# A change to a kernel

A Trainium2 kernel in Tile. Each change is traced through the code before it is run; then its result is given, and at the end why.

## The inputs

From the reference program:

~~~python
kernel_name = 'mk_adaln_ffn_d2_seqx_r8_230b3b'
~~~

The reference program's inputs, by name, type and shape:

~~~text
x: float32 [8, 256, 128]
itok_B_0_2: int32 [8]
itok_B_0_8: int32 [8]
L0_cond_W1: float32 [128, 32]
L0_cond_b1: float32 [32]
L0_cond_v: float32 [32]
L0_ffn_gate_weight: float32 [8, 128]
L0_ffn_w1: float32 [8, 512, 128]
L0_ffn_b1: float32 [8, 512]
L0_ffn_w2: float32 [8, 128, 512]
L0_ffn_b2: float32 [8, 128]
L1_cond_W1: float32 [10, 128, 32]
L1_cond_b1: float32 [10, 32]
L1_cond_W2: float32 [10, 32, 128]
L1_cond_b2: float32 [10, 128]
L1_cond_gamma: float32 [10, 128]
L1_cond_beta: float32 [10, 128]
L1_ffn_gate_w: float32 [128, 8]
L1_ffn_w1: float32 [8, 128, 512]
L1_ffn_b1: float32 [8, 512]
L1_ffn_w2: float32 [8, 512, 128]
L1_ffn_b2: float32 [8, 128]
L1_ffn_gamma: float32 [128]
L1_ffn_beta: float32 [128]
~~~

## The kernel

This version passes the check below. Parts that the changes do not touch are left out, as marked.

~~~python
import itertools
from collections import deque
from contextlib import ExitStack
import concourse.bass as bass
import concourse.tile as tile
from concourse import mybir
from concourse.masks import make_identity
from concourse._compat import with_exitstack
F32 = mybir.dt.float32
I32 = mybir.dt.int32
BF16 = mybir.dt.bfloat16
AF = mybir.ActivationFunctionType
# ... lines 13 to 15 left out
SP, PE, DVE = mybir.EngineType.SP, mybir.EngineType.PE, mybir.EngineType.DVE
ACT, POOL = mybir.EngineType.Activation, mybir.EngineType.Pool
PSUM = bass.MemoryType.PSUM
DRAM = bass.MemoryType.DRAM
B, S, D = 8, 256, 128
P = 128
NT = B * S // P
NG = 4
GT = NT // NG
GN = GT * P
UNITS = [(0, 0, 4), (1, 0, 4), (2, 0, 4), (3, 0, 2), (3, 2, 2)]
NU = len(UNITS)
SLOTS = {2: 17, 3: 21, 4: 39}
E, HC = 8, 4
A = 32
LANE = 64
NL = 10
KTH = 4 * 128 * 6 - 1
NEG = -1.0e30
LN_EPS = 1.0e-5
NSCR = 15
RCAP = NT * P
ROWS = E * RCAP
ROW_BITS = 15
RW = D + 2
NSLOT = SLOTS[NU - 1]
SURE = 36
EARLY = 6
FIRST = 3
CLASSES = 3
SETTLED = max(SLOTS[NU - 2] + E, 4 * EARLY + E - 1)
SETTLED_FIRST = max(SLOTS[NU - 2] + E, 4 * FIRST + E - 1)
PLACED = SURE - 5
LATE = B - EARLY
assert PLACED >= SETTLED and LATE * 2 == GT
# ... lines 51 to 57 stand in the diff
FORWARD = 3
PRIMED = 3
AHEAD = 2
TOGETHER = 4
C_W1 = 0
C_G0 = C_W1 + A
C_G1 = C_G0 + E
C_B10 = C_G1 + E
C_B20 = C_B10 + E * HC
C_B11 = C_B20 + E
C_B21 = C_B11 + E * HC
C_LG = C_B21 + E
# ... lines 70 to 75 stand in the diff
    return (b, b + 1) if nt == GT else (b, b)
@with_exitstack
def tile_adaln_ffn_d2(ctx: ExitStack, tc: tile.TileContext, x, ptype, lang, cols, b1v,
                      w10, w20, w11d, w21d, lw1, lw2, lgb, out):
    nc = tc.nc
    xv = x.rearrange("(g b) (p u) d -> g b p u d", b=2, u=2)
    const = ctx.enter_context(tc.tile_pool(name="const", bufs=1))
    first = ctx.enter_context(tc.tile_pool(name="first", bufs=E))
    keep = ctx.enter_context(tc.tile_pool(name="keep", bufs=NG))
    work = ctx.enter_context(tc.tile_pool(name="work", bufs=2))
    small = ctx.enter_context(tc.tile_pool(name="small", bufs=4))
    dram = ctx.enter_context(tc.tile_pool(name="dram", bufs=1, space=DRAM))
    psb = ctx.enter_context(tc.tile_pool(name="psb", bufs=4, space=PSUM))
    psy = ctx.enter_context(tc.tile_pool(name="psy", bufs=2, space=PSUM))
    pss = ctx.enter_context(tc.tile_pool(name="pss", bufs=2, space=PSUM))
    xg, xp = [], []
    for g in range(NG):
        xg.append(keep.tile([P, GT, XW], F32, tag="xg", name=f"xg{g}"))
        xp.append(work.tile([P, 2, S], F32, tag="scr", name=f"xp{g}", bufs=NSCR))
    ptb = const.tile([P, B], I32, name="ptb")
    lgi = const.tile([P, B], I32, name="lgi")
    col = const.tile([P, NCOL], F32, name="col")
    bva = const.tile([A, 2], F32, name="bva")
    ident = const.tile([P, P], F32, name="ident")
    beginning = ExitStack()
    beginning.enter_context(tc.manual_schedule(engines={PE, DVE, ACT, POOL}))
    ones = const.tile([P, P], F32, name="ones")
    nc.vector.memset(ones, 1.0)
    make_identity(nc, ident)
    used = const.tile([P, E], F32, name="used")
    nc.vector.memset(used, 0.0)
    nc.gpsimd.dma_start(out=col, in_=cols)
    nc.gpsimd.dma_start(out=ptb, in_=ptype.partition_broadcast(P))
    for g in range(NG - 1):
        for i, queue in enumerate((nc.sync, nc.scalar)):
# ... lines 111 to 113 left out
    nc.sync.dma_start(out=lgi, in_=lang.partition_broadcast(P))
    for g in range(NG):
        for i in range(2):
            nc.sync.dma_start(out=xg[g][:, 2 * i:2 * i + 2, :D], in_=xv[g, i])
    w10s, w20s = [], []
    for e in range(E):
        t = first.tile([P, HC * P], F32, tag="w1", name=f"w10_{e}")
        nc.sync.dma_start(out=t, in_=w10[e])
        w10s.append(t)
        t = first.tile([P, HC, D], F32, tag="w2", name=f"w20_{e}")
        nc.sync.dma_start(out=t, in_=w20[e])
        w20s.append(t)
    for g in range(NG):
        nc.gpsimd.memset(xg[g][:, :, XW - 1:], 1.0)
    of_tile = const.tile([P, 2, 2], F32, name="of_tile")
    nc.gpsimd.memset(of_tile, 1.0)
    for sign, last in ((1, 0), (-1, A - 1)):
        nc.gpsimd.affine_select(out=of_tile, in_=of_tile, pattern=[[-sign * A, 2], [-2 * sign * A, 2]],
                                compare_op=ALU.is_ge, fill=0.0, base=last, channel_multiplier=sign)
    hide = work.tile([P, HC, GN], F32, tag="hT", name="hide")[:, :3, :]
    nc.vector.memset(hide, 0.0)
    for i, (sign, keeps) in enumerate(((-1, ALU.is_ge), (1, ALU.is_ge), (1, ALU.not_equal))):
        nc.gpsimd.affine_select(out=hide[:, i, :], in_=hide[:, i, :],
                                pattern=[[sign, 2], [-sign, 2], [-2 * sign, P]], compare_op=keeps, fill=NEG,
                                base=0, channel_multiplier=2 * sign)
    at_home = const.tile([P, B], F32, name="at_home")
    nc.gpsimd.memset(at_home, NEG)
    nc.gpsimd.affine_select(out=at_home, in_=at_home, pattern=[[-A, NG], [-1, 2]], compare_op=ALU.is_equal, fill=0.0,
                            base=0, channel_multiplier=1)
    jrow = const.tile([P, 2], F32, name="jrow")
    nc.gpsimd.iota(jrow, pattern=[[1, 2]], base=0, channel_multiplier=2,
                   allow_small_or_imprecise_dtypes=True)
    ptf = const.tile([P, B], F32, name="ptf")
    nc.gpsimd.tensor_copy(ptf, ptb)
    e0 = const.tile([P, B], F32, name="e0")
    nc.gpsimd.tensor_scalar(e0, ptf, 0.0, None, ALU.is_equal)
    e1 = const.tile([P, B], F32, name="e1")
    nc.gpsimd.tensor_scalar(e1, ptf, 1.0, None, ALU.is_equal)
    kind = const.tile([P, B], I32, name="kind")
# ... lines 153 to 174 stand in the diff
    def scratch(name):
        return work.tile([P, 2, S], F32, tag="scr", name=name, bufs=NSCR)
    front = work.tile([P, HC, GN], F32, tag="hT", name="front").rearrange("p c n -> p (c n)")
# ... lines 178 to 183 stand in the diff
            nc.tensor.matmul(idle[:, :rhs.shape[1]], lhsT=weights, rhs=rhs, start=True, stop=True)
    pass_time(6, ones, ones)
    vw = small.tile([P, 2, A], F32, tag="sl", name="vw", bufs=1)
    nc.vector.memset(vw, 0.0)
    bv = const.tile([P, 2], F32, name="bv")
    def turned_tokens(g):
        tp = psb.tile([P, GT, P], F32, tag="big", name=f"xTp{g}")
        for t in range(GT):
            nc.tensor.transpose(tp[:, t, :], xp[g][:, t // 2, t % 2 * P:(t % 2 + 1) * P], ident)
        xT[g] = keep.tile([P, GN], F32, tag="xT", name=f"xT{g}")
        (nc.scalar.copy if g < NG - 1 else nc.vector.tensor_copy)(xT[g], tp.rearrange("p t d -> p (t d)"))
    units, inner, gps = {}, {}, {}
    def products(g):
        units[g] = psb.tile([P, P], F32, tag="big", name=f"units{g}")
        for t in range(GT):
            nc.tensor.matmul(units[g][t * A:(t + 1) * A, :], lhsT=col[:, C_W1:C_W1 + A],
                             rhs=xT[g][:, t * P:(t + 1) * P], start=True, stop=True)
    def bent(g):
        inner[g] = const.tile([P, P], F32, name=f"inner{g}")
        nc.scalar.activation(inner[g], units[g], AF.Tanh, bias=bv[:, 0:1])
    gates_at, gates_of = {}, {}
    def gate_logits(g):
        gates_at[g] = psb.tile([P, P], F32, tag="big", name=f"g0p{g}")
        for t in range(GT):
            nc.tensor.matmul(gates_at[g][t * A:(t + 1) * A, :], lhsT=col[:, C_G0:C_G0 + A],
                             rhs=xT[g][:, t * P:(t + 1) * P], start=True, stop=True)
    def gates_down(g):
        gates_of[g] = work.tile([P, P], F32, tag="gT", name=f"g0s{g}")
        nc.scalar.copy(gates_of[g], gates_at[g])
    def gates_turned(g, space):
        gates_at[g] = space[0].tile([P, GT, A], F32, tag=space[1], name=f"g0t{g}")
        nc.tensor.transpose(gates_at[g].rearrange("p t c -> p (t c)"), gates_of[g], ident)
    def taken(g):
        nc.scalar.copy(xg[g][:, :, D:D + E], gates_at[g][:, :, :E])
    sp = pss.tile([P, S], F32, tag="sm", name="scp")
    def scores(groups):
        for u in range(2):
            for g in groups:
                nc.tensor.matmul(sp[g * A:(g + 1) * A, :].rearrange("b (p u) -> b p u", u=2)[:, :, u],
# ... lines 223 to 228 left out
    for t in range(GT):
        nc.tensor.matmul(bvp[t * A:(t + 1) * A, :], lhsT=ident[:A, :A], rhs=bva, start=True, stop=True)
    nc.vector.tensor_copy(bv, bvp)
    nc.vector.tensor_scalar(vw[:, :, :2], of_tile, bv[:, 1:2], None, ALU.mult)
# ... lines 233 to 246 left out
    for i, flag in enumerate((e0, e1)):
        own = small.tile([P, B], F32, tag="own", name=f"own{i}", bufs=2)
        nc.vector.tensor_tensor(own, flag, at_home, ALU.mult)
        nc.vector.tensor_reduce(out8[:, i:i + 1], own, AX.X, ALU.add)
    nc.vector.tensor_tensor(out8[:, 2:3], out8[:, 0:1], out8[:, 1:2], ALU.add)
    apart = nc.vector.tensor_scalar(out8[:, 2:3], out8[:, 2:3], -1.0, NEG, ALU.mult, ALU.add)
    cnt = const.tile([P, 2, B], F32, name="cnt")
    def places(jt):
        c1 = small.tile([P, 2], F32, tag="c1", name=f"c1_{jt}")
        nc.vector.tensor_scalar(c1[:, 0:1], jrow[:, jt:jt + 1], float(2 - S), None, ALU.add)
        nc.vector.tensor_scalar(c1[:, 1:2], jrow[:, jt:jt + 1], -1.0, 1.0, ALU.mult, ALU.add)
        nc.vector.tensor_scalar(cnt[:, jt, :], e0, c1[:, 0:1], float(S - 1), ALU.mult, ALU.add)
        nc.vector.scalar_tensor_tensor(cnt[:, jt, :], e1, c1[:, 1:2], cnt[:, jt, :], ALU.mult, ALU.add)
    def table(b):
        return nc.values_load(kind[0:1, b:b + 1], engines=(DVE,), min_val=0, max_val=2,
                              skip_runtime_bounds_check_because="2 - 2 e0 - e1, of flags")
# ... lines 263 to 284 left out
    tops = [psb.tile([P, S], F32, tag="big", name="top0"), pss.tile([P, S], F32, tag="sm", name="top1")]
    idle = pss.tile([P, GN], F32, tag="sm", name="idle2")
    for g in range(1, NG):
        pair = psb.tile([P, 2, S], F32, tag="big", name=f"tops{g}")
# ... lines 289 to 298 left out
    def probs(b):
        g, i = b // 2, b % 2
        m = scratch(f"probs{b}")
        at = tables.pop(b) if b in tables else table(b)
# ... lines 303 to 316 left out
    def scaled(b):
# ... lines 318 to 322 left out
        nc.vector.tensor_tensor(pooled[b], pp[:, :, :D], rs.unsqueeze(2).to_broadcast([P, 2, D]), ALU.mult)
        nc.vector.tensor_tensor(logit.rearrange("p e t -> p t e")[:, 2 * b:2 * b + 2, :], pp[:, :, D:D + E],
                                rs.unsqueeze(2).to_broadcast([P, 2, E]), ALU.mult)
    def turned(g, space):
        tp = space[0].tile([P, GT, P], F32, tag=space[1], name=f"poolTp{g}")
        for t in range(GT):
            nc.tensor.transpose(tp[:, t, :], pooled[2 * g + t // 2][:, t % 2, :], ident)
        poolT[g] = keep.tile([P, GN], F32, tag="poolT", name=f"poolT{g}")
        nc.vector.tensor_copy(poolT[g], tp.rearrange("p t d -> p (t d)"))
        done.add(("pool", g))
    for b in range(B):
# ... lines 334 to 336 left out
    BIG, Y, SM = (psb, "big"), (psy, "y"), (pss, "sm")
# ... lines 338 to 345 left out
    turned(0, SM)
# ... lines 347 to 349 left out
    def poolings():
# ... lines 351 to 353 left out
        yield
        yield
        for g in range(1, NG):
            turned(g, SM)
            yield
            yield
# ... lines 360 to 363 left out
    nc.gpsimd.iota(rank, pattern=[[-1, E]], base=E, channel_multiplier=0,
# ... lines 365 to 367 left out
    nc.gpsimd.affine_select(out=tri, in_=tri, pattern=[[1, P]], compare_op=ALU.is_gt, fill=0.0,
                            base=0, channel_multiplier=-1)
# ... lines 370 to 372 left out
    nc.gpsimd.iota(eoff, pattern=[[RCAP, E]], base=0, channel_multiplier=0,
                   allow_small_or_imprecise_dtypes=True)
    dest = const.tile([P, 2, NT], I32, name="dest")
    nc.gpsimd.iota(dest.rearrange("p s (n t) -> p s n t", t=2), pattern=[[1, 2], [4 * P, B], [2, 2]], base=0,
                   channel_multiplier=4)
    full = const.tile([P, NT], F32, name="full")
    nc.gpsimd.iota(full, pattern=[[P, NT]], base=P, channel_multiplier=0,
                   allow_small_or_imprecise_dtypes=True)
    begun = const.tile([P, NT], F32, name="begun")
    nc.gpsimd.iota(begun, pattern=[[P, NT]], base=1, channel_multiplier=0,
# ... lines 383 to 385 left out
    nc.gpsimd.affine_select(out=upto, in_=upto, pattern=[[1, E], [-1, E]], compare_op=ALU.is_ge, fill=0.0,
                            base=0, channel_multiplier=0)
    kth = const.tile([P, NSLOT], F32, name="kth")
    nc.gpsimd.iota(kth, pattern=[[1, NSLOT]], base=0, channel_multiplier=0,
                   allow_small_or_imprecise_dtypes=True)
    empty = work.tile([P, GT, RW], F32, tag="zr", name="empty", bufs=4)
    nc.gpsimd.memset(empty, 0.0)
    steps = const.tile([P, SEARCH + 1, 3], I32, name="steps")
    nc.gpsimd.memset(steps, 0)
    half = SEARCH - 2
    nc.gpsimd.tensor_copy(steps[:, half + 1, :], kth[:, 1:4])
    nc.gpsimd.tensor_scalar(steps[:, half, :], kth[:, 1:4], 2.0, None, ALU.mult)
    known = 1
    while known < half + 1:
        n = min(known, half + 1 - known)
        nc.gpsimd.tensor_scalar(steps[:, half + 1 - known - n:half + 1 - known, :], steps[:, half + 1 - n:half + 1, :],
                                float(4 ** known), None, ALU.mult)
# ... lines 403 to 412 stand in the diff
    b2r = const.tile([E, P], F32, name="b2r")
    nc.vector.tensor_copy(b2r, b2p)
    def rows_to_dram(src, n, name):
        tp = pss.tile([P, P], F32, tag="sm", name=f"gTp_{name}")
        nc.tensor.transpose(tp[:n, :], src, ident)
        ts = work.tile([P, P], F32, tag="gT", name=f"gT_{name}")
        nc.vector.tensor_copy(ts[:n, :], tp[:n, :])
        d = dram.tile([n, P], F32, name=f"gd_{name}")
        nc.gpsimd.dma_start(out=d, in_=ts[:n, :])
        return d
    def threshold():
        lflat = logit.rearrange("p e t -> p (e t)")
        def below(values, name):
            n = values.shape[1]
            c = small.tile([P, 3], BF16, tag="kc", name=f"kc_{name}")
            for i in range(n):
                flags = small.tile([P, P], BF16, tag="flags", name=f"fl_{name}_{i}", bufs=2)
# ... lines 430 to 432 left out
            tot = pss.tile([P, 3], F32, tag="sm", name=f"kt_{name}")
# ... lines 434 to 437 left out
        nc.vector.tensor_scalar(found, tot, float(KTH), -1.0, ALU.is_gt, ALU.mult)
        for k, low in enumerate((*range(29, 0, -2), 0)):
# ... lines 440 to 442 left out
            for _ in range(SEARCH_GAP if k else 0):
                yield
            tot = below(trial.bitcast(F32), str(low))
            ok = small.tile([P, 3], F32, tag="ok", name=f"ok_{low}")[:, :n]
            up = small.tile([P, 1], F32, tag="up", name=f"up_{low}")
            nc.vector.tensor_scalar(ok, tot, float(KTH), None, ALU.is_le, ALU.add, accum_out=up)
            bits = small.tile([P, 1], I32, tag="bits", name=f"bits_{low}")
            nc.vector.tensor_scalar(bits, up, float(1 << low), None, ALU.mult)
            after = small.tile([P, 1], I32, tag="found", name=f"found_{low}")
            nc.vector.tensor_tensor(after, found, bits, ALU.bitwise_xor)
            found = after
        gate = const.tile([P, P], F32, name="gate")
        nc.vector.scalar_tensor_tensor(gate, lflat, found.bitcast(F32), lflat, ALU.is_ge, ALU.mult)
# ... lines 456 to 467 stand in the diff
            st = small.tile([P, 6], F32, tag="st", name=f"st_{name}_{t}")
            nc.vector.bn_stats(st, src[:, t, :])
            nc.vector.bn_aggr(mv[:, t, :], st)
            if t % 2:
                yield
        ve = small.tile([P, GT], F32, tag="ve", name=f"ve_{name}")[:, :nt]
        nc.vector.tensor_scalar(ve, mv[:, :nt, 1], LN_EPS, None, ALU.add)
# ... lines 475 to 489 stand in the diff
        nt = v.shape[1]
        mx = small.tile([P, GT], F32, tag="mx", name=f"mx_{name}")[:, :nt]
        nc.vector.tensor_reduce(mx, v, AX.X, ALU.max)
        s = small.tile([P, GT, E], F32, tag="s", name=f"s_{name}")[:, :nt, :]
        nc.vector.tensor_tensor(s, v, over_experts(mx), ALU.is_equal)
        nc.vector.tensor_tensor(s, s, rank.unsqueeze(1).to_broadcast([P, nt, E]), ALU.mult)
        ms = small.tile([P, GT], F32, tag="ms", name=f"ms_{name}")[:, :nt]
        nc.vector.tensor_reduce(ms, s, AX.X, ALU.max)
        oh = small.tile([P, GT, E], F32, tag="oh", name=f"oh_{name}")[:, :nt, :]
        nc.vector.tensor_tensor(oh, s, over_experts(ms), ALU.is_equal)
# ... lines 500 to 502 left out
    last, lists, scatters, tiles = [None], {}, [], []
# ... lines 504 to 511 left out
    nc.sync.dma_start(out=b2all.rearrange("p e d -> p (e d)"),
                      in_=b2d.rearrange("e d -> (e d)").partition_broadcast(P))
    for n in range(EARLY, B):
        nc.sync.dma_start(out=ys[n * 4 * P:(n + 1) * 4 * P, :].rearrange("(p t) d -> p t d", t=GT), in_=empty[:, :, :D])
    rows = xs.rearrange("(p m t) c -> p m (t c)", p=P, t=GT)
    nc.sync.dma_start(out=rows, in_=empty.rearrange("p t c -> p (t c)").unsqueeze(1).to_broadcast(list(rows.shape)))
    def cumulated(f, name):
        shape = [P, CLASSES, E, E]
        c3 = small.tile(shape, F32, tag="c3", name=f"c3_{name}", bufs=1)
        nc.vector.tensor_tensor(c3, upto.unsqueeze(1).to_broadcast(shape), f.unsqueeze(2).to_broadcast(shape), ALU.mult)
        cf = small.tile([P, CLASSES, E], F32, tag="cf", name=f"cf_{name}", bufs=2)
# ... lines 523 to 526 left out
    def tiles_of(counts, edges, name, f=None):
        c2 = small.tile([P, E, NT], F32, tag="c2", name=f"c2_{name}", bufs=1)
        nc.vector.tensor_tensor(c2, counts.unsqueeze(2).to_broadcast([P, E, NT]),
                                edges.unsqueeze(1).to_broadcast([P, E, NT]), ALU.is_ge)
        if f is None:
            f = small.tile([P, E], F32, tag="f", name=f"nf_{name}", bufs=2)
        nc.vector.tensor_reduce(f, c2, AX.X, ALU.add)
        return f
    def listed(f, cf, first, k0, k1, name, skip=0):
        n, ne, counted = k1 - k0, CLASSES * E, kth[:, skip:skip + k1 - k0]
        shape = [P, n, ne]
        past = small.tile(shape, F32, tag="past", name=f"past_{name}", bufs=1)
        nc.vector.tensor_tensor(past, counted.unsqueeze(2).to_broadcast(shape),
                                cf.rearrange("p i e -> p (i e)").unsqueeze(1).to_broadcast(shape), ALU.is_ge)
        ek = small.tile([P, n], F32, tag="ek", name=f"ek_{name}", bufs=1)
        nc.vector.tensor_reduce(ek, past, AX.X, ALU.add)
        for i in range(1, CLASSES):
            nc.vector.scalar_tensor_tensor(ek, past[:, :, i * E - 1], -float(E), ek, ALU.mult, ALU.add)
        step = small.tile([P, ne], F32, tag="step", name=f"step_{name}", bufs=1)
        fl = first.rearrange("p i e -> p (i e)")
        nc.vector.tensor_tensor(step[:, :ne - 1], fl[:, :ne - 1], fl[:, 1:], ALU.subtract)
        nc.vector.tensor_copy(step[:, ne - 1:], fl[:, ne - 1:])
        nc.vector.tensor_tensor(step, step, f.rearrange("p i e -> p (i e)"), ALU.add)
        nc.vector.tensor_tensor(past, past, step.unsqueeze(1).to_broadcast(shape), ALU.mult)
        row = small.tile([P, n], F32, tag="row", name=f"row_{name}", bufs=1)
        nc.vector.tensor_reduce(row, past, AX.X, ALU.add)
        nc.vector.tensor_tensor(row, counted, row, ALU.subtract)
        nc.vector.tensor_scalar(row, row, fl[:, 0:1], None, ALU.add)
        nc.vector.tensor_scalar(row, row, float(P), None, ALU.mult)
        nc.vector.scalar_tensor_tensor(row, ek, float(RCAP), row, ALU.mult, ALU.add)
        nc.vector.tensor_scalar(row, row, float(ROWS), None, ALU.min)
        nc.vector.tensor_scalar(ek, ek, float(E - 1), None, ALU.min)
        rows = const.tile([P, 2, n], I32, name=f"rows_{name}")
        nc.vector.scalar_tensor_tensor(rows[:, 0, :], ek, float(1 << ROW_BITS), row, ALU.mult, ALU.add)
        nc.vector.tensor_copy(rows[:, 1, :], ek)
        return rows
    def adapt(u, acc):
        g, o, nt = UNITS[u]
        n, t0 = nt * P, g * GT + o
        batches = range(t0 // 2, (t0 + nt) // 2)
        x2T = work.tile([P, GN], F32, tag="x2T", name=f"x2T{u}")[:, :n]
# ... lines 568 to 651 stand in the diff
        nc.vector.scalar_tensor_tensor(rest, oh1, NEG, lg, ALU.mult, ALU.add)
        oh2, l2 = top_one(rest, f"q{u}")
        yield
# ... lines 655 to 662 stand in the diff
        if u:
            nc.vector.tensor_copy(sofar[:, 0, :], last[0])
        else:
            nc.vector.memset(sofar[:, 0, :], 0.0)
# ... lines 667 to 674 stand in the diff
        nc.tensor.matmul(flat[:, :nt * E], lhsT=tri, rhs=sel.rearrange("p t e -> p (t e)"), start=False, stop=True)
        for s in range(2):
            nc.vector.tensor_scalar(zr[s][:, :, D + 1], th, 0.5 - s, 0.5, ALU.mult, ALU.add)
        yield
        at = small.tile([P, GT, E], F32, tag="at", name=f"at_{u}")[:, :nt, :]
        nc.vector.tensor_tensor(at, kp[:, :nt, :], eoff.unsqueeze(1).to_broadcast([P, nt, E]), ALU.add)
        if u in SLOTS:
            counts = small.tile([P, E], F32, tag="counts", name=f"counts{u}", bufs=2)
            nc.vector.tensor_copy(counts, kp[:, nt, :])
        for i, n0 in enumerate((FIRST, EARLY)):
            if t0 < 2 * n0 <= t0 + nt:
                some = small.tile([P, E], F32, tag="some", name=f"some{i}", bufs=1)
                nc.vector.tensor_copy(some, kp[:, 2 * n0 - t0, :])
                tiles_of(some, begun, f"some{i}", holding[:, i, :])
        for s, oh in enumerate((oh1, oh2)):
            wh = small.tile([P, GT, E], F32, tag="s", name=f"wh{u}_{s}")[:, :nt, :]
            nc.vector.tensor_tensor(wh, oh, at, ALU.mult)
            pos = small.tile([P, GT], I32, tag="pos", name=f"pos{u}_{s}")[:, :nt]
            with nc.allow_low_precision("whole numbers below 2 ** 24"):
                nc.vector.tensor_reduce(pos, wh, AX.X, ALU.add)
            for t in range(nt):
                move = nc.gpsimd.indirect_dma_start(
                    out=xs, out_offset=bass.IndirectOffsetOnAxis(ap=pos[:, t:t + 1], axis=0),
                    in_=zr[s][:, t, :], in_offset=None)
                tc.declare_no_dep(move.ins, group="scattered", reason="no two tokens share a row")
                tc.add_to_no_dep_group("scattered", move.ins)
                scatters.append((u, move.ins.name))
                tc.add_to_no_dep_group(f"scattered {u}", move.ins)
                for v in range(u):
                    if v in SLOTS:
                        tc.declare_no_dep(move.ins, group=f"loads {v}", reason="full tiles get no more rows")
            yield
        if u in SLOTS:
            k0, k1 = SLOTS.get(u - 1, 0), SLOTS[u]
            f = tiles_of(counts, begun if u == NU - 1 else full, str(u))
            at2, f2, new = (small.tile([P, CLASSES, E], F32, tag=t, name=f"{t}{u}", bufs=1) for t in ("at2", "f2", "new"))
            known = [P, CLASSES - 1, E]
            nc.vector.tensor_copy(at2[:, 0, :], used)
            nc.vector.tensor_tensor(at2[:, 1:, :], f.unsqueeze(1).to_broadcast(known), holding, ALU.min)
            nc.vector.tensor_tensor(at2[:, 1:, :], at2[:, 1:, :], used.unsqueeze(1).to_broadcast(known), ALU.max)
            nc.vector.tensor_tensor(f2[:, :CLASSES - 1, :], at2[:, 1:, :], at2[:, :CLASSES - 1, :], ALU.subtract)
            nc.vector.tensor_tensor(f2[:, CLASSES - 1, :], f, at2[:, CLASSES - 1, :], ALU.subtract)
            cf = cumulated(f2, str(u))
            lists[u] = listed(f2, cf, at2, k0, min(k1, SURE), str(u))
            if u == NU - 1:
                total = const.tile([P, 1], I32, name="total")
                nc.vector.tensor_copy(total, cf[:, CLASSES - 1, E - 1:])
                tiles.append(total)
                lists[NU] = listed(f2, cf, at2, SURE, k1, "rest", SURE - k0)
            if u < NU - 1:
                nc.vector.tensor_tensor(new, cf, f2, ALU.subtract)
                nc.vector.tensor_scalar(new, new, -1.0, float(k1 - k0), ALU.mult, ALU.add)
# ... lines 727 to 730 left out
    behind = deque()
    waiting = deque()
    def run(key, steps):
        yield from steps
        done.add(key)
    ready = itertools.count(-GATES_GAP)
    gates0 = []
    def pump():
        if gd0:
            n = next(ready)
            if not n:
                gates0.append(gd0[0])
            if waiting and n >= 0 and n % DRAIN == 0:
                waiting.popleft()()
        if behind:
            if next(behind[0], done) is done:
                behind.popleft()
# ... lines 748 to 750 left out
    def layer(name, act, sources, w1s, w2s, cb1, cb2, gates, before, then, early):
        accs, missing = {}, [E] * NU
        def accumulate(u, e, y, bias):
            g, o, nt = UNITS[u]
# ... lines 755 to 770 left out
        def second(u, e, hT):
# ... lines 772 to 781 left out
            else:
                y = scratch(f"y_{name}{u}_{e}").rearrange("p a b -> p (a b)")[:, :n]
                nc.scalar.activation(y, yp, AF.Identity, bias=b2)
                waiting.append(lambda u=u, e=e, y=y: accumulate(u, e, y, None))
        due = deque()
        for u, (g, o, nt) in enumerate(UNITS):
            n = nt * P
            finished((before, g))
            for e in range(E):
                hT = work.tile([P, HC, GN], F32, tag="hT", name=f"hT_{name}{u}_{e}")[:, :, :n]
                for c in range(HC):
                    hp = psb.tile([P, GN], F32, tag="big", name=f"hp_{name}{u}_{e}_{c}")[:, :n]
# ... lines 794 to 809 left out
    def expert(k, *engines):
        rows, i = slot(k)
        return nc.values_load(rows[0:1, 1, i:i + 1], engines=engines, min_val=0, max_val=E - 1,
                              skip_runtime_bounds_check_because="at most E - 1, a sum of flags")
    weights = {}
    def first_products(k):
        rows, i = slot(k)
        both = nc.values_load(rows[0:1, 0, i:i + 1], engines=(SP,), min_val=0, max_val=((E - 1) << ROW_BITS) + ROWS,
                              skip_runtime_bounds_check_because="at most E - 1, and at most ROWS")
        at = (both & ((1 << ROW_BITS) - 1)).with_bounds(min_val=0, max_val=ROWS)
# ... lines 820 to 823 left out
    def fetch(k):
# ... lines 825 to 828 left out
        at, wt = weights.pop(k)
        xt = work.tile([P, RW], F32, tag="xt", name=f"xt{k}", bufs=LEAD + 2 * AHEAD + 6)
        move = nc.sync.dma_start(out=xt, in_=xs[bass.ds(at, P), :])
        for v, name in scatters if k in (0, *SLOTS.values()) else ():
            if v <= u:
                tc.add_manual_dep(move.ins, name, SYNC, reason="rows of full tiles")
# ... lines 835 to 839 left out
    def number(k, engine):
        if (k, engine) not in numbers:
            rows, i = slot(k)
            n = min(TOGETHER, (SLOTS[listing(k)] if k >= SURE else min(SLOTS[listing(k)], SURE)) - k)
            _, some = nc.values_load_multi_w_load_instructions(
                rows[0:1, 1, i:i + n], engines=(engine,), min_val=0, max_val=E - 1,
                skip_runtime_bounds_check_because="at most E - 1, a sum of flags")
# ... lines 847 to 850 left out
        tp = pss.tile([P, P], F32, tag="sm", name=f"xtp{k}")
# ... lines 852 to 857 left out
    def hidden(k, xt, wt, xc):
        hp = psb.tile([P, HC, P], F32, tag="big", name=f"hps{k}")
# ... lines 860 to 868 left out
    def output(k, xt, hT, b2):
        ek = expert(k, PE)
        yp = psy.tile([P, D], F32, tag="y", name=f"yps{k}")
        for c in range(HC):
            nc.tensor.matmul(yp, lhsT=hT[:, c, :], rhs=w21[:, bass.ds(ek, 1), c * D:(c + 1) * D],
                             start=(c == 0), stop=(c == HC - 1))
        yt = first.tile([P, HC, D], F32, tag="w2", name=f"yt{k}")[:, 0, :]
        nc.vector.scalar_tensor_tensor(yt, yp, xt[:, D + 1:D + 2], b2, ALU.mult, ALU.add)
        if k >= PLACED:
            return k, yt
        move = nc.gpsimd.indirect_dma_start(
            out=ys, out_offset=bass.IndirectOffsetOnAxis(ap=xt.bitcast(I32)[:, D:D + 1], axis=0),
            in_=yt, in_offset=None, bounds_check=2 * NT * P - 1, oob_is_err=False)
        tc.declare_no_dep(move.ins, group="outputs", reason="no two outputs share a row")
        tc.add_to_no_dep_group("outputs", move.ins)
        for settled, n0, n1 in ((SETTLED_FIRST, 0, FIRST), (SETTLED, FIRST, EARLY)):
            if k >= settled:
                tc.declare_no_dep(move.ins, group=f"settled {n1}", reason="no more outputs for these batches")
            if k == settled - 1:
                for n in range(n0, n1):
                    load(n, slice(0, 2), nc.sync, f"settled {n1}")
    yv = ys.rearrange("(n p t s) d -> n p t (s d)", n=B, t=2, s=2)
    of = out.rearrange("b (p u) d -> b p u d", u=2)
    loaded = deque()
    brought_back = []
    def load(n, part, queue, group=None):
        if not brought_back:
            brought_back.extend(work.tile([P, 2, 2 * D], F32, tag="scr", name=f"yg{m}", bufs=NSCR) for m in range(B))
        y = brought_back[n][:, part, :]
        move = queue.dma_start(out=y, in_=yv[n, :, part, :])
        if group:
            tc.add_to_no_dep_group(group, move.ins)
        loaded.append((n, part, y))
# ... lines 902 to 912 left out
    def home(k, xt):
        even = small.tile([P, 1], I32, tag="even", name=f"even{k}", bufs=2)
        move = nc.vector.tensor_scalar(even, xt.bitcast(I32)[:, D:D + 1], -2, None, ALU.bitwise_and)
        if k < SURE:
            tc.keep_in_program_order(move)
        at = small.tile([P, 1], F32, tag="atf", name=f"atf{k}", bufs=2)
        nc.vector.tensor_copy(at, even)
        tag, bufs = {PLACED: ("part", 2), PLACED + 1: ("x2T", 2)}.get(k, ("acc", 3))
        homes[k] = work.tile([P, GN], F32, tag=tag, name=f"home{k}", bufs=bufs)
        move = nc.vector.tensor_scalar(homes[k], places[0], at, None, ALU.is_equal)
        if k < SURE:
            tc.keep_in_program_order(move)
    def brought(k, yt, sums, begin, ends=0):
        for i in range(GT):
            nc.tensor.matmul(sums[i // 2][:, i % 2, :], lhsT=homes[k][:, i * P:(i + 1) * P], rhs=yt,
                             start=begin and i % 2 == 0, stop=i // 2 < ends and i % 2 == 1)
    def pairs(name):
        return [psb.tile([P, 2, D], F32, tag="big", name=f"{name}{i}") for i in range(LATE)]
    places, placed = [], []
    fetched, flipped, hid = deque(), deque(), deque()
    def proceed(ahead, between=lambda: None):
        if len(flipped) > ahead:
            hid.append(hidden(*flipped.popleft()))
        between()
        if len(hid) > ahead:
            placed.append(output(*hid.popleft()))
    def ahead(k):
        if k < SURE:
            finished(("first", listing(k)))
            fetched.append(fetch(k))
    def early():
        for k in range(LEAD + PRIMED):
            ahead(k)
        for _ in range(PRIMED):
# ... lines 947 to 952 stand in the diff
        hid.append(hidden(*flipped.popleft()))
    for k in range(PRIMED, SURE):
        ahead(k + LEAD)
        if k == SLOTS[NU - 2]:
            while len(flipped) > 1 or len(hid) > 1:
                proceed(1)
        if k == SETTLED - 1:
            places.append(work.tile([P, GN], F32, tag="part", name="places"))
            tc.keep_in_program_order(nc.gpsimd.iota(
                places[0], pattern=[[4 * P, LATE], [2, 2], [4, P]], base=EARLY * 4 * P, channel_multiplier=0,
                allow_small_or_imprecise_dtypes=True))
            more = nc.values_load(tiles[0][0:1, 0:1], engines=(SP, PE, DVE, ACT, POOL), min_val=0, max_val=NSLOT,
                                  skip_runtime_bounds_check_because="a count of tiles")
        flipped.append(turn(*fetched.popleft()))
        pump()
        proceed(AHEAD, pump)
    while behind:
        pump()
    ending = ExitStack()
    ending.enter_context(tc.manual_schedule(engines={PE, DVE, ACT, POOL, SP}))
    hid.append(hidden(*flipped.popleft()))
    for n in range(EARLY, B):
        load(n, slice(0, 2), nc.sync)
    store(nc.sync, *add())
    placed = [p for p in placed if p]
    placed.append(output(*hid.popleft()))
    store(nc.sync, *add())
    placed.append(output(*hid.popleft()))
    hid.append(hidden(*flipped.popleft()))
    late = pairs("late")
    store(nc.sync, *add())
    placed.append(output(*hid.popleft()))
    for k in range(SURE - PLACED - 3):
        brought(*placed[k], late, not k)
    for _ in range(2):
        store(nc.sync, *add())
    placed.append(output(*hid.popleft()))
    for k in range(SURE - PLACED - 3, SURE - PLACED):
        brought(*placed[k], late, False, LATE * (k == SURE - PLACED - 1))
    for _ in range(5, EARLY):
        store(nc.sync, *add())
    lasts = [add() for _ in range(LATE)]
# ... lines 995 to 997 left out
    with tc.If(more > SURE - SLOTS[NU - 2]):
# ... lines 999 to 1005 left out
def kernel(**inputs):
# ... lines 1007 to 1009 left out
    from concourse import mybir as _mybir
    from concourse.bass_utils import run_bass_kernel_spmd as _run
    i = {k: _np.asarray(v) for k, v in inputs.items()}
    def rows(a):
        return a.reshape(E, HC, P).transpose(2, 0, 1).reshape(P, E * HC)
    cols = _np.concatenate([
        i["L0_cond_W1"], i["L0_ffn_gate_weight"].T, i["L1_ffn_gate_w"],
        rows(i["L0_ffn_b1"]), i["L0_ffn_b2"].T, rows(i["L1_ffn_b1"]), i["L1_ffn_b2"].T,
        i["L1_ffn_gamma"][:, None], i["L1_ffn_beta"][:, None]], axis=1)
    lw2 = _np.zeros((NL, A + 1, D + 1), i["L1_cond_W2"].dtype)
    lw2[:, :A, :D] = i["L1_cond_W2"]
    lw2[:, :A, D] = i["L1_cond_b1"]
    lw2[:, A, :D] = i["L1_cond_b2"]
# ... lines 1023 to 1038 left out
    for name, a in arrays.items():
        a = _np.ascontiguousarray(a)
        ins[f"in_{name}_dram"] = a
        args.append(nc.dram_tensor(f"in_{name}_dram", a.shape, _mybir.dt.from_np(a.dtype), kind="ExternalInput").ap())
    args.append(nc.dram_tensor("out_0_dram", (B, S, D), F32, kind="ExternalOutput").ap())
# ... lines 1044 to 1047 left out
~~~

## The check

Each version is built for the chip and then run in the instruction-level simulator with its race detector on. The run must end, and the outputs must be finite and agree with the reference within bounds. A version can fail by a data race, a semaphore race, a deadlock, NaN or inf, wrong values, a read of memory that it has not written, or a refusal by the build. The simulator fills memory that was never written with NaN and refuses most reads of bytes that still belong to an earlier tile. Tile gives a tile its slot at its first write; tiles of one tag take their slots in the order in which the code first writes them, while other ready work may be reordered; a deadlock over slots is found when the kernel is built. The race detector takes semaphore waits and drains, with what follows from them, as order. Queue order serves between TensorE's matmuls and transposes, except in the row-tile case below; on another engine it does not order a compute instruction's write after an earlier compute instruction's read, whatever the distance. It also counts as data races, when nothing orders them, two engines on one PSUM bank and 32-partition quadrant, reads included; two matmuls from different row tiles of one tiling mode into one bank and quadrant; and two Pool instructions in which different Q7 cores both read or both write the same 16 partitions, the cores being counted from each operand's start partition. A wait on an engine's compute instruction covers its earlier compute instructions. Most reads of SBUF or PSUM bytes last written under another tensor's name are refused, padding included.

## Change 1, to the kernel above

~~~diff
--- before.py
+++ after.py
@@ -51,7 +51,6 @@
 NOWHERE = 1 << 20
 SEARCH = 16
 SEARCH_GAP = 3
-CHAIN_GAP = 5
 GATES_GAP = 16
 DRAIN = 4
 LEAD = 5
@@ -70,6 +69,9 @@
 C_LB = C_LG + 1
 NCOL = C_LB + 1
 XW = D + E + 1
+AW = A + 1 + E
+ZW = D + 1 + E
+LOWEST = -3.0e38
 def halves(u):
     g, o, nt = UNITS[u]
     b = (g * GT + o) // 2
@@ -153,22 +155,6 @@
     nc.gpsimd.tensor_scalar(ptf, e0, -2.0, 2.0, ALU.mult, ALU.add)
     nc.gpsimd.tensor_tensor(ptf, ptf, e1, ALU.subtract)
     nc.gpsimd.tensor_copy(kind, ptf)
-    lws, las, lgs = [], [], []
-    langs = [nc.values_load(lgi[0:1, b:b + 1], engines=(SP,), min_val=0, max_val=NL - 1,
-                            skip_runtime_bounds_check_because="a language's number") for b in range(B)]
-    for u, (g, o, nt) in enumerate(UNITS):
-        la = const.tile([LANE + A + 1, D + 1], F32, name=f"lw2_{u}")
-        las.append(la)
-        for i, b in enumerate(halves(u)):
-            if nt == GT or not i:
-                t = const.tile([P, A], F32, name=f"lw1_{b}")
-                nc.sync.dma_start(out=t, in_=lw1[bass.ds(langs[b] * P, P), :])
-                lws.append(t)
-            nc.sync.dma_start(out=la[i * LANE:i * LANE + A + 1, :], in_=lw2[bass.ds(langs[b] * (A + 1), A + 1), :])
-            if nt == GT or not i:
-                t = const.tile([P, 2 * D], F32, name=f"lgb_{b}")
-                nc.sync.dma_start(out=t, in_=lgb[bass.ds(langs[b], 1), :].rearrange("o w -> (o w)").partition_broadcast(P))
-                lgs.append(t)
     logit = const.tile([P, E, NT], F32, name="logit")
     xT, poolT, resid, gd0 = {}, {}, {}, {}
     done = set()
@@ -178,6 +164,28 @@
     fwd, bwd, top = (front[:, GN + i * S:GN + (i + 1) * S] for i in range(3))
     nc.gpsimd.memset(fwd[:, 0:1], NEG)
     nc.gpsimd.memset(bwd[:, S - 1:], NEG)
+    lws = const.tile([P, B, AW], F32, name="lw1")
+    las = const.tile([P, NU, ZW], F32, name="lw2")
+    lgs = const.tile([P, B, 2 * D], F32, name="lgb")
+    scales = const.tile([2 * B, D], F32, name="scales")
+    lanes = [slice(i * LANE, i * LANE + AW) for i in range(2)]
+    nc.gpsimd.memset(lws[:, :, A:A + 1], 0.0)
+    nc.gpsimd.memset(las, 0.0)
+    for i in range(2):
+        nc.gpsimd.affine_select(out=las[:, :, D + 1:], in_=las[:, :, D + 1:], pattern=[[0, NU], [-1, E]],
+                                compare_op=ALU.not_equal, fill=1.0, base=-(i * LANE + A + 1), channel_multiplier=1)
+    langs = [nc.values_load(lgi[0:1, b:b + 1], engines=(SP,), min_val=0, max_val=NL - 1,
+                            skip_runtime_bounds_check_because="a language's number") for b in range(B)]
+    for u, (g, o, nt) in enumerate(UNITS):
+        for i, b in enumerate(halves(u)):
+            if nt == GT or not i:
+                nc.sync.dma_start(out=lws[:, b, :A], in_=lw1[bass.ds(langs[b] * P, P), :])
+            nc.sync.dma_start(out=las[i * LANE:i * LANE + A + 1, u, :D + 1],
+                              in_=lw2[bass.ds(langs[b] * (A + 1), A + 1), :])
+            if nt == GT or not i:
+                of_lang = lgb[bass.ds(langs[b], 1), :]
+                nc.sync.dma_start(out=lgs[:, b, :], in_=of_lang.rearrange("o w -> (o w)").partition_broadcast(P))
+                nc.sync.dma_start(out=scales[2 * b:2 * b + 2, :], in_=of_lang.rearrange("o (w d) -> (o w) d", w=2))
     idle = pss.tile([P, GN], F32, tag="sm", name="idle")
     def pass_time(n, weights, rhs):
         for _ in range(n):
@@ -403,10 +411,15 @@
         known += n
     nowhere = const.tile([P, GT], F32, name="nowhere")
     nc.gpsimd.memset(nowhere, float(NOWHERE))
-    has = [const.tile([LANE + A + 1, S], F32, name=f"ha{i}") for i in range(2)]
-    for ha in has:
-        for i in range(2):
-            nc.gpsimd.memset(ha[i * LANE + A:i * LANE + A + 1, :], 1.0)
+    has = [const.tile([LANE + AW, S], F32, name=f"ha{i}") for i in range(2)]
+    floor = const.tile([P, 1], F32, name="floor")
+    nc.gpsimd.memset(floor, LOWEST)
+    for i in range(2):
+        nc.gpsimd.memset(floor[i * LANE:i * LANE + A + 1, :], 1.0)
+        nc.gpsimd.memset(floor[i * LANE:i * LANE + A, :], 0.0)
+    x2s = [const.tile([P, GT, ZW], F32, name=f"x2_{i}") for i in range(2)]
+    for x2 in x2s:
+        nc.gpsimd.memset(x2[:, :, D:], 0.0)
     beginning.close()
     b2p = pss.tile([E, P], F32, tag="sm", name="b2p")
     nc.tensor.transpose(b2p, col[:, C_B21:C_B21 + E], ident)
@@ -456,12 +469,59 @@
         yield
         yield
         gd0[0] = rows_to_dram(gate, P, "L0")
+    shift = const.tile([P, B, E], F32, name="shift")
+    last_shift = const.tile([P, E], F32, name="last_shift")
+    def riding():
+        pinned = tc.keep_in_program_order
+        wg = small.tile([P, 2, E], F32, tag="wg", name="wg", bufs=1)
+        for i, at in enumerate((C_LG, C_LB)):
+            pinned(nc.vector.tensor_scalar(wg[:, i, :], col[:, C_G1:C_G1 + E], col[:, at:at + 1], None, ALU.mult))
+        yield
+        sums = pss.tile([P, 2, E], F32, tag="sm", name="wg_sums")
+        pinned(nc.tensor.matmul(sums.rearrange("p w e -> p (w e)"), lhsT=ones, rhs=wg.rearrange("p w e -> p (w e)"),
+                                start=True, stop=True))
+        turned = pss.tile([P, 2 * B], F32, tag="sm", name="scalesT")
+        pinned(nc.tensor.transpose(turned, scales, ident[:2 * B, :2 * B]))
+        wc = small.tile([P, E], F32, tag="wc", name="wc", bufs=1)
+        pinned(nc.vector.scalar_tensor_tensor(wc, sums[:, 0, :], -1.0 / D, wg[:, 0, :], ALU.mult, ALU.add))
+        pinned(nc.vector.tensor_copy(last_shift, sums[:, 1, :]))
+        shape = [P, 2 * B, E]
+        wb = scratch("wb").rearrange("p a b -> p (a b)")[:, :2 * B * E]
+        pinned(nc.vector.tensor_tensor(wb.rearrange("p (b e) -> p b e", e=E), turned.unsqueeze(2).to_broadcast(shape),
+                                       wc.unsqueeze(1).to_broadcast(shape), ALU.mult))
+        yield
+        yield
+        sums = pss.tile([P, B, 2, E], F32, tag="sm", name="wb_sums")
+        pinned(nc.tensor.matmul(sums.rearrange("p b w e -> p (b w e)"), lhsT=ones, rhs=wb, start=True, stop=True))
+        back = pss.tile([P, NU, 2, A + 1], F32, tag="sm", name="lw2T")
+        for u in range(NU):
+            for i in range(2):
+                rows = slice(i * LANE, i * LANE + A + 1)
+                pinned(nc.tensor.transpose(back[:, u, i, :], las[rows, u, :D], ident[rows, rows]))
+        wb = wb.rearrange("p (b w e) -> p b w e", b=B, w=2)
+        pinned(nc.vector.scalar_tensor_tensor(lws[:, :, A + 1:], sums[:, :, 0, :], -1.0 / D, wb[:, :, 0, :],
+                                              ALU.mult, ALU.add))
+        pinned(nc.vector.tensor_copy(shift, sums[:, :, 1, :]))
+        lw2T = scratch("lw2T").rearrange("p a b -> p (a b)")[:, :NU * 2 * (A + 1)]
+        lw2T = lw2T.rearrange("p (u i a) -> p u i a", u=NU, i=2)
+        pinned(nc.vector.tensor_copy(lw2T, back))
+        yield
+        yield
+        through = pss.tile([P, NU, E], F32, tag="sm", name="through")
+        for u in range(NU):
+            for i, b in enumerate(halves(u)):
+                pinned(nc.tensor.matmul(through[i * LANE:i * LANE + A + 1, u, :], lhsT=lw2T[:, u, i, :],
+                                        rhs=lws[:, b, A + 1:], start=True, stop=True))
+        for i in range(2):
+            rows = slice(i * LANE, i * LANE + A + 1)
+            pinned(nc.vector.tensor_copy(las[rows, :, D + 1:], through[rows]))
+        yield
     def tokens_first(src, nt, name):
         tp = pss.tile([P, GT, P], F32, tag="sm", name=name)
         for t in range(nt):
             nc.tensor.transpose(tp[:, t, :], src[:, t * P:(t + 1) * P], ident)
         return tp[:, :nt, :]
-    def normed(src, dst, name, wait=0):
+    def spread(src, name):
         nt = src.shape[1]
         mv = small.tile([P, GT, 2], F32, tag="mv", name=f"mv_{name}")
         for t in range(nt):
@@ -475,15 +535,12 @@
         rstd = small.tile([P, GT], F32, tag="rstd", name=f"rstd_{name}")[:, :nt]
         nc.gpsimd.tensor_tensor(rstd, ve, nhalf[:, :nt], ALU.pow)
         yield
-        for _ in range(wait):
-            yield
-        for t in range(nt):
-            move = nc.vector.tensor_scalar(dst[:, t, :], src[:, t, :], mv[:, t, 0:1], rstd[:, t:t + 1],
-                                           ALU.subtract, ALU.mult)
-            if wait:
-                tc.keep_in_program_order(move)
-            if t == 1:
-                yield
+        return mv, rstd
+    def normed(src, dst, by):
+        mv, rstd = by
+        for t in range(src.shape[1]):
+            yield nc.vector.tensor_scalar(dst[:, t, :], src[:, t, :], mv[:, t, 0:1], rstd[:, t:t + 1],
+                                          ALU.subtract, ALU.mult)
     def over_experts(v):
         return v.unsqueeze(2).to_broadcast([P, v.shape[1], E])
     def top_one(v, name):
@@ -568,84 +625,67 @@
         nc.vector.tensor_tensor(x2T, acc, xT[g][:, o * P:o * P + n], ALU.add)
         yield
         fp = tokens_first(acc, nt, f"fp{u}")
-        x2 = work.tile([P, GT, D], F32, tag="x2", name=f"x2_{u}")[:, :nt, :]
-        nc.vector.tensor_tensor(x2, fp, xg[g][:, o:o + nt, :D], ALU.add)
-        yield
-        m, lanes = n // 2, [slice(0, A), slice(LANE, LANE + A)]
-        hp = psb.tile([LANE + A, S], F32, tag="big", name=f"adp{u}")[:, :m]
+        x2 = x2s[u % 2][:, :nt, :]
+        nc.vector.tensor_tensor(x2[:, :, :D], fp, xg[g][:, o:o + nt, :D], ALU.add)
+        yield
+        m = n // 2
+        hp = psb.tile([LANE + AW, S], F32, tag="big", name=f"adp{u}")[:, :m]
         ha = has[u % 2][:, :m]
         for i, b in enumerate(halves(u)):
-            nc.tensor.matmul(hp[lanes[i], :], lhsT=lws[b], rhs=x2T[:, i * m:(i + 1) * m], start=True, stop=True)
+            nc.tensor.matmul(hp[lanes[i], :], lhsT=lws[:, b, :], rhs=x2T[:, i * m:(i + 1) * m], start=True, stop=True)
         for lane in lanes:
-            nc.vector.tensor_scalar(ha[lane, :], hp[lane, :], las[u][lane, D:D + 1], 0.0, ALU.add, ALU.max)
-        yield
-        yield
-        dps = [psb.tile([P, 2, D], F32, tag="big", name=f"dp{u}_{i}") for i in range(2)]
+            nc.vector.tensor_scalar(ha[lane, :], hp[lane, :], las[lane, u, D:D + 1], floor[lane, :], ALU.add, ALU.max)
+        yield
+        yield
+        dps = [psb.tile([P, 2, ZW], F32, tag="big", name=f"dp{u}_{i}") for i in range(2)]
         for t in range(nt // 2):
             for i, lane in enumerate(lanes):
-                rows = slice(lane.start, lane.stop + 1)
-                nc.tensor.matmul(dps[i][:, t, :], lhsT=ha[rows, t * P:(t + 1) * P], rhs=las[u][rows, :D],
+                nc.tensor.matmul(dps[i][:, t, :], lhsT=ha[lane, t * P:(t + 1) * P], rhs=las[lane, u, :],
                                  start=True, stop=True)
-        z = work.tile([P, GT, D], F32, tag="xr", name=f"xr{u}")[:, :nt, :]
+        z = work.tile([P, GT, ZW], F32, tag="xr", name=f"xr{u}")[:, :nt, :]
         for i in range(2):
             part = slice(i * nt // 2, (i + 1) * nt // 2)
             nc.vector.tensor_tensor(z[:, part, :], dps[i][:, :nt // 2, :], x2[:, part, :], ALU.add)
+        z, raw, x2 = z[:, :, :D], z[:, :, D + 1:], x2[:, :, :D]
         yield
         last_unit = u == NU - 1
-        yield from normed(z, z, f"l{u}", int(last_unit))
+        by = yield from spread(z, f"l{u}")
+        for t, move in enumerate(normed(z, z, by)):
+            if last_unit:
+                tc.keep_in_program_order(move)
+            if t == 1:
+                yield
+        lg = small.tile([P, GT, E], F32, tag="ex", name=f"lg{u}")[:, :nt, :]
+        nc.vector.tensor_tensor(lg, raw, over_experts(by[1]), ALU.mult)
+        for i, b in enumerate(batches):
+            of_b = lg[:, 2 * i:2 * i + 2, :]
+            nc.vector.tensor_tensor(of_b, of_b, shift[:, b:b + 1, :].to_broadcast([P, 2, E]), ALU.add)
         if not last_unit:
             yield
         for i, b in enumerate(batches):
             zb = z[:, 2 * i:2 * i + 2, :]
-            nc.vector.tensor_tensor(zb, zb, lgs[b][:, :D].unsqueeze(1).to_broadcast([P, 2, D]), ALU.mult)
-            nc.vector.tensor_tensor(zb, zb, lgs[b][:, D:].unsqueeze(1).to_broadcast([P, 2, D]), ALU.add)
+            nc.vector.tensor_tensor(zb, zb, lgs[:, b:b + 1, :D].to_broadcast([P, 2, D]), ALU.mult)
+            nc.vector.tensor_tensor(zb, zb, lgs[:, b:b + 1, D:].to_broadcast([P, 2, D]), ALU.add)
             yield
         zr = [work.tile([P, GT, RW], F32, tag="zr", name=f"zr{u}_{s}", bufs=4)[:, :nt, :] for s in range(2)]
         zn = zr[0][:, :, :D]
-        yield from normed(z, zn, f"f{u}", 3 * last_unit)
+        by = yield from spread(z, f"f{u}")
         if nt == GT:
             resid[g] = keep.tile([P, GT, D], F32, tag="xT", name=f"resid{g}")
         elif not o:
             resid[g] = const.tile([P, GT, D], F32, name=f"resid{g}")
         r = resid[g][:, o:o + nt, :]
+        nc.vector.tensor_tensor(lg, lg, over_experts(by[1]), ALU.mult)
+        nc.vector.tensor_tensor(lg, lg, last_shift.unsqueeze(1).to_broadcast([P, nt, E]), ALU.add)
+        if not last_unit:
+            for t, _ in enumerate(normed(z, zn, by)):
+                if t == 1:
+                    yield
         nc.gpsimd.tensor_tensor(r, x2, z, ALU.add)
         if not last_unit:
             nc.scalar.copy(zr[1][:, :, :D], zn)
         for s in range(2):
             nc.gpsimd.tensor_copy(zr[s].bitcast(I32)[:, :, D], dest[:, s, t0:t0 + nt])
-        for _ in range(CHAIN_GAP if nt == GT else not last_unit):
-            yield
-        zp = psb.tile([P, GT, P], F32, tag="big", name=f"znp{u}")[:, :nt, :]
-        for t in range(nt):
-            nc.tensor.transpose(zp[:, t, :], zn[:, t, :], ident)
-        if nt == GT:
-            zt = keep.tile([P, GN], F32, tag="poolT", name=f"znT{u}")
-        else:
-            zt = work.tile([P, n], F32, tag="znT", name=f"znT{u}", bufs=1)
-        nc.vector.tensor_scalar(zt, zp.rearrange("p t d -> p (t d)"), col[:, C_LG:C_LG + 1],
-                                col[:, C_LB:C_LB + 1], ALU.mult, ALU.add)
-        yield
-        if not last_unit:
-            yield
-        if nt == GT:
-            lq = pss.tile([P, P], F32, tag="sm", name=f"l1q{u}")
-            for t in range(nt):
-                nc.tensor.matmul(lq[t * A:(t + 1) * A, :], lhsT=col[:, C_G1:C_G1 + A], rhs=zt[:, t * P:(t + 1) * P],
-                                 start=True, stop=True)
-            ls = work.tile([P, P], F32, tag="gT", name=f"l1s{u}")
-            nc.vector.tensor_copy(ls, lq)
-            yield
-            yield
-            lp = pss.tile([P, GT, A], F32, tag="sm", name=f"l1p{u}")
-            nc.tensor.transpose(lp.rearrange("p t c -> p (t c)"), ls, ident)
-            lp = lp[:, :, :E]
-        else:
-            lp = pss.tile([P, GT, E], F32, tag="sm", name=f"l1p{u}")[:, :nt, :]
-            for t in range(nt):
-                nc.tensor.matmul(lp[:, t, :], lhsT=zt[:, t * P:(t + 1) * P], rhs=col[:, C_G1:C_G1 + E],
-                                 start=True, stop=True)
-        lg = small.tile([P, GT, E], F32, tag="ex", name=f"lg{u}")[:, :nt, :]
-        nc.vector.tensor_copy(lg, lp)
         oh1, l1 = top_one(lg, f"p{u}")
         yield
         rest = small.tile([P, GT, E], F32, tag="ex2", name=f"rest{u}")[:, :nt, :]
@@ -655,8 +695,6 @@
         th = small.tile([P, GT], F32, tag="den", name=f"th{u}")[:, :nt]
         nc.vector.tensor_tensor(th, l1, l2, ALU.subtract)
         nc.scalar.activation(th, th, AF.Tanh, scale=0.5)
-        if last_unit:
-            tc.keep_in_program_order(nc.scalar.copy(zr[1][:, :, :D], zn))
         sel = small.tile([P, GT, E], BF16, tag="sel", name=f"sel{u}")[:, :nt, :]
         nc.vector.tensor_tensor(sel, oh1, oh2, ALU.add)
         sofar = small.tile([P, GT + 1, E], BF16, tag="sofar", name=f"sofar{u}", bufs=2)[:, :nt + 1, :]
@@ -667,8 +705,14 @@
         for t in range(nt):
             nc.vector.tensor_tensor(sofar[:, t + 1, :], sofar[:, t, :], sel[:, t, :], ALU.add)
         last[0] = sofar[:, nt, :]
-        yield
-        yield
+        if last_unit:
+            for move in normed(z, zn, by):
+                tc.keep_in_program_order(move)
+            tc.keep_in_program_order(nc.scalar.copy(zr[1][:, :, :D], zn))
+        yield
+        yield
+        for _ in range(2 if nt == GT else 0):
+            yield
         kp = pss.tile([P, GT + 1, E], F32, tag="sm", name=f"kp{u}")[:, :nt + 1, :]
         flat = kp.rearrange("p t e -> p (t e)")
         nc.tensor.matmul(flat, lhsT=one16, rhs=sofar.rearrange("p t e -> p (t e)"), start=True, stop=False)
@@ -947,6 +991,7 @@
             flipped.append(turn(*fetched.popleft()))
     behind.append(run("poolings", poolings()))
     behind.append(run("threshold", threshold()))
+    behind.append(run("riding", riding()))
     layer("first", AF.Gelu_apprx_tanh, poolT, w10s, w20s, C_B10, C_B20, gates0, "pool", adapt,
           early)
     for _ in range(AHEAD):
~~~

### Trace

1. Hunks in order.
- CHAIN_GAP removed; its use is removed too.
- New constants: AW = 41, ZW = 137, LOWEST.
- Per-unit (lw2) and per-batch (lw1, lgb) weight tiles replaced by `lws` [128,8,41], `las` [128,5,137] and `lgs`; new `scales` [16,128]; Pool memsets, `affine_select`, SP DMAs; `lanes` = 0:41 and 64:105.
- `has` grows to [105,256]; new `floor` and `x2s`, filled by Pool memsets.
- New generator `riding`: tag "sm" tiles `wg_sums`, `scalesT`, `wb_sums`, `lw2T`, `through`; tag "scr" tiles `wb`, `lw2T`; writes `lws[:, :, A + 1:]`, `las[rows, :, D + 1:]`, `shift`, `last_shift`.
- `normed` split into `spread` and `normed`.
- `adapt`: wider `hp`, `dps`, `z`; logits computed from `raw`; old transpose path removed.
- Last-unit normalisation moved later; `riding` queued in `behind`.

2. SBUF space. Added per partition: `lws` 1312 B against 8×128, `las` 2740 B against 5×516, `x2s` 2×2192 against the removed "x2" tag 2×2048, "xr" +2×144, `scales` 512, `shift` 256, `wg`, `wc`, `floor`, `last_shift` under 200 together. Removed: "znT" 1024. Net growth is about 1 KiB; the total cannot be formed from the printed lines.

3. PSUM sizes. `dps` 2×137×4 = 1096 B; `back` 5×2×33×4 = 1320 B; `wb_sums` 8×2×8×4 = 512 B; `through` 160 B; `turned` 64 B. Each fits one 2 KiB bank.

4. Are all bytes of the new SBUF tiles written before they are read?
- `lws`: columns 0..31 by DMA for b = 0..7 (halves give (0,1), (2,3), (4,5), (6,6), (7,7)), column 32 by `memset(lws[:, :, A:A + 1], 0.0)`, columns 33..40 in `riding`.
- `las`: `memset(las, 0.0)` covers everything.
- `scales`: rows 2b, 2b+1 for all eight b, so 0..15.
- `floor`: whole memset to LOWEST, then rows 0..32 and 64..96 to 1.0, then 0..31 and 64..95 to 0.0. Result: row 32 and 96 hold 1.0, rows 33..40 and 97..104 hold LOWEST.
- `x2s`: columns 128..136 by memset, columns :D by the add in `adapt` for `:nt`, the only tiles read.
- `ha[lane, :]` is written in full over 41 rows before `dps` reads it.
No unwritten byte is read here.

5. Emission order of `riding` against `adapt`. `behind` is worked from its head, `next(behind[0], done)`, and `riding` is appended before `layer` is called, so it is traced completely before any later entry. The lines that queue `adapt` are left out.

6. The identity in `las`. `base=-(i * LANE + A + 1)`, `channel_multiplier=1`, pattern −1 over E: the value p − (64i+33) − e is zero at p = 33+e and p = 97+e, where `fill=1.0` lands. `riding` overwrites rows 0..32 and 64..96 of those columns only, so rows 33..40 and 97..104 keep the identity. Both calls start at partition 0 for input and output, so each Q7 core stays on its own 16 partitions.

7. Values. `ha` rows 0..31 = max(hp + b1, 0). Row 32: `hp` is 0 from the zero column; `las[32, u, D]` is `lw2[:, A, D]` = 0; max(0, 1) = 1. Rows 33..40 = x2·V, with V = g·wc − mean(g·wc), passed by LOWEST. `raw` = ha·`through` + x2·V + 0 = z·V. V is centred, so `raw`·rstd equals (z after the first normalisation)·(g·wc); `shift` adds Σ β·wc. `wc` is centred, so the second rstd and `last_shift` = Σ LB·G give the old logits. `wb` index 2b+w matches "(b w e)". The algebra agrees.

8. The `floor` memsets on Pool. `floor[64:97]` counted from its start partition puts core 0 on partitions 64..79, whereas `memset(floor, LOWEST)` puts core 4 there. Do two cores write the same 16 partitions unordered? The Trainium skill, "GPSIMD Engine Reference", states that consecutive Pool instructions are no barrier between cores. These writes overlap in bytes of one tile, so Tile tracks them as write after write; whether that becomes a semaphore on one engine is not in the printed lines. A possible race, left open.

9. "sm" slots, two of them. `wg_sums` and `scalesT` take both; their readers `wc`, `last_shift` and `wb` need neither a third slot nor later work. `wb_sums` and `lw2T` follow; the readers of `wb_sums` and the copy of `back` come before `through`. No cycle among these lines. "scr" gains two short-lived tiles out of 15.

10. The transposes into `back`. The loop is `for u ... for i in range(2): rows = slice(i * LANE, i * LANE + A + 1)` with `nc.tensor.transpose(back[:, u, i, :], las[rows, u, :D], ident[rows, rows])`.
- u=0, i=0: operands on partitions 0..32, output bytes 0..131 of `back`, partitions 0..127.
- u=0, i=1: operands on partitions 64..96, output bytes 132..263, partitions 0..127.
- u=2, i=1: start 64, bytes 660..791.
- u=4, i=1: start 64, bytes 1188..1319.
The Trainium skill, "TensorE: Matmul & The Clock Gate", states that a transpose is a matmul and that the row position follows the start partition of the SBUF operands. With 33 rows starting at 0 and at 64, the two are different row tiles of the same shape. All ten write the one tile `back`, one bank, all four quadrants. The Trainium skill, "PSUM — Partial Sum Buffer", states that different row tiles may not use one bank at the same time and that software has to synchronise them.

11. What orders i=0 before i=1? The column ranges are disjoint, so the two share no bytes. `keep_in_program_order` fixes issue order, and Tile gives two TensorE instructions queue order only, which the check does not accept across row tiles. No instruction of another engine stands between them, and the waits for `las` and the slot are met at the first transpose. The same file keeps `dps[0]` and `dps[1]` as separate tiles for exactly these two lanes; `back` has no such split. The pair u=0, i=0 and u=0, i=1 is an unordered bank conflict on every schedule.

12. Remaining matmuls. `through` and `hp` contract over 128 partitions from 0 and differ in output partitions 0 and 64: column tiles, different quadrants, one row tile. `dps[i]` has one lane per bank. The `scales` transpose has its own tile. The `x2s[u % 2]` reuse by u+2 is a write after Pool's read `r = x2 + z` on one tile, which Tile tracks. Operand legality: Pool touches only SBUF; each new DVE op has at most one PSUM tensor input; the `ha` op has pointer scalars at the same start partition as its input.

13. Weighing. No refusal by the build follows from the printed lines, though the space margin is unknown. The `floor` writes come earlier and would fall in the same class if unordered. The `back` transposes give a conflict on every schedule, met in `riding` before any output exists. The forecast is a data race: two row tiles writing one PSUM bank and quadrant.

Verdict before the run: it fails with a data race (chance of passing: 12 in 100).

### Result

The version failed with a data race.

~~~text
PsumBankConflict: PSUM bank conflict (core 0): PE WRITE(lw2T_1148) and the earlier PE WRITE(lw2T_1148) both use PSUM bank 7, partitions 0-31, and nothing orders them: the earlier instruction is PE instruction #234 and engine PE is only synchronized with PE instructions through #230. PSUM collision: two Tensor Engine matmuls from different row tiles (stationary operands at SBUF partitions 0 and 64, tiling mode 64x128) write the same PSUM bank quadrant (partitions 0-127 and 0-127) without ordering. The PE array runs different row tiles of one tiling mode concurrently; on trn2 this is NRT error 1004 (PSUM_COLLISION) at 4 or more fp32 columns per matmul and silently wrong sums at 1-2 columns.
Prior Instruction I-1149 :  PE Matmult wait:S[DMAHW2_49]>=80 out=[dt.float32@lw2T_1148_set:[[330, 128], [1, 33]]] in=[dt.float32@ident_93_set:[[128, 33], [1, 33]], dt.float32@lw2_194_set:[[685, 33], [1, 128]]] start_tensor_calc=True stop_tensor_calc=True is_transpose=True tile_size=(64, 128) tile_position=(0, 0)  update:S[PE_49]++1
Current Instruction I-1150 :  PE Matmult wait:S[DMAHW6_49]>=80 out=[dt.float32@lw2T_1148_set+33:[[330, 128], [1, 33]]] in=[dt.float32@ident_93_set+8256:[[128, 33], [1, 33]], dt.float32@lw2_194_set+43840:[[685, 33], [1, 128]]] start_tensor_calc=True stop_tensor_calc=True is_transpose=True tile_size=(64, 128) tile_position=(64, 0)  update:S[PE_49]++1
~~~

## Trying a fix

Steps 10 and 11 found it: PE #234 and its successor are the u=0 transposes into `lw2T_1148` at offsets 0 and 33, from row tiles 0 and 64. A repair needs one row tile per bank: one transpose of rows 0..96 per unit, whose gap `memset(las, 0.0)` fills.

~~~diff
--- before.py
+++ after.py
@@ -494,15 +494,14 @@
         sums = pss.tile([P, B, 2, E], F32, tag="sm", name="wb_sums")
         pinned(nc.tensor.matmul(sums.rearrange("p b w e -> p (b w e)"), lhsT=ones, rhs=wb, start=True, stop=True))
-        back = pss.tile([P, NU, 2, A + 1], F32, tag="sm", name="lw2T")
+        both = LANE + A + 1
+        back = pss.tile([P, NU, both], F32, tag="sm", name="lw2T")
         for u in range(NU):
-            for i in range(2):
-                rows = slice(i * LANE, i * LANE + A + 1)
-                pinned(nc.tensor.transpose(back[:, u, i, :], las[rows, u, :D], ident[rows, rows]))
+            pinned(nc.tensor.transpose(back[:, u, :], las[:both, u, :D], ident[:both, :both]))
         wb = wb.rearrange("p (b w e) -> p b w e", b=B, w=2)
         pinned(nc.vector.scalar_tensor_tensor(lws[:, :, A + 1:], sums[:, :, 0, :], -1.0 / D, wb[:, :, 0, :],
                                               ALU.mult, ALU.add))
         pinned(nc.vector.tensor_copy(shift, sums[:, :, 1, :]))
-        lw2T = scratch("lw2T").rearrange("p a b -> p (a b)")[:, :NU * 2 * (A + 1)]
-        lw2T = lw2T.rearrange("p (u i a) -> p u i a", u=NU, i=2)
+        lw2T = scratch("lw2T").rearrange("p a b -> p (a b)")[:, :NU * both]
+        lw2T = lw2T.rearrange("p (u a) -> p u a", u=NU)
         pinned(nc.vector.tensor_copy(lw2T, back))
         yield
@@ -511,5 +510,6 @@
         for u in range(NU):
             for i, b in enumerate(halves(u)):
-                pinned(nc.tensor.matmul(through[i * LANE:i * LANE + A + 1, u, :], lhsT=lw2T[:, u, i, :],
+                rows = slice(i * LANE, i * LANE + A + 1)
+                pinned(nc.tensor.matmul(through[rows, u, :], lhsT=lw2T[:, u, rows],
                                         rhs=lws[:, b, A + 1:], start=True, stop=True))
         for i in range(2):
~~~

All five transposes now start at partition 0 with 97 rows, so `back` sees one row tile. It takes 5×97×4 = 1940 B of a 2048 B bank, and `lw2T` takes 485 of 512 scratch columns. Tile and slot counts stay. The matrices for `through` keep their values. What remains is a fault hidden behind the first one, in the pinned last unit or in the new `adapt` arithmetic, so passing is likely but not sure. Chance of passing: 76 in 100.

The patched version passed the check.

The run confirms that one row tile for `back` passes the check; the patched version was not run on a chip. The patch cures the fault: each transpose now reads both lanes from partition 0. The try said that a repair needs one row tile per bank, which is stricter than the rule: row tiles may share a bank when a wait orders their writes. It keeps the folded logits and gives up that a lane 0 transpose could start before lane 1's rows had arrived. `dps` already keeps its lanes in two tiles, and the printed lines show no other place to mend.

## Why change 1 failed

The rule comes from the Trainium skill, "PSUM — Partial Sum Buffer": different row tiles may not write one bank at once, and software must order them. Queue order is not enough. The same page reports error 1004 from 4 fp32 columns up, and these transposes write 33, so on a chip the pair should raise it whenever the two overlap (not run). Before the change these transposes did not exist.

The trace in hindsight. Steps 10 and 11 decided it.

One clause of step 11 is false: "the waits for `las` and the slot are met at the first transpose". The second transpose carries a DMA wait of its own, on another semaphore than the first one's. It orders nothing between the two transposes.

Step 8's doubt about the `floor` memsets is settled for the checker: the patched version keeps those lines. It also keeps step 7's algebra. The build accepted the space that step 2 could not total. Step 5 rested on left-out lines.

To carry over. When a change adds matmuls or TensorE transposes whose SBUF operands start at different partitions, such as 0 and 64, check whether their outputs share a PSUM bank and quadrant with no wait that orders them. Disjoint columns and issue order do not separate row tiles of one tiling mode within a bank and quadrant.
